# A change to a kernel

A Trainium2 kernel in Tile for eight cores. Each change is traced through the code before it is run; then its result is given, and at the end why.

## The inputs

From the reference program:

~~~python
kernel_name = 'mk_sandwich_d1_jaxref_r2_2a031b'
~~~

The reference program's inputs, by name, type and shape, before any split over the cores:

~~~text
L0_attn_x: bfloat16 [4, 2048, 512]
L0_attn_Wq: bfloat16 [512, 512]
L0_attn_bq: bfloat16 [512]
L0_attn_Wk: bfloat16 [512, 512]
L0_attn_bk: bfloat16 [512]
L0_attn_Wv: bfloat16 [512, 512]
L0_attn_bv: bfloat16 [512]
L0_attn_Wo: bfloat16 [512, 512]
L0_attn_bo: bfloat16 [512]
L0_ffn_weight: bfloat16 [512, 512]
L0_ffn_bias: bfloat16 [512]
L0_ffn_so_conv_w: bfloat16 [128, 4]
L0_ffn_so_conv_b: bfloat16 [128]
L0_ffn_so_gamma: bfloat16 [128]
L0_ffn_so_beta: bfloat16 [128]
L0_ffn_so_lin_w: bfloat16 [512, 128]
L0_ffn_so_lin_b: bfloat16 [512]
L0_ffn_si_conv_w: bfloat16 [128, 4]
L0_ffn_si_conv_b: bfloat16 [128]
L0_ffn_si_gamma: bfloat16 [128]
L0_ffn_si_beta: bfloat16 [128]
L0_ffn_si_lin_w: bfloat16 [512, 128]
L0_ffn_si_lin_b: bfloat16 [512]
~~~

## The kernel

This version passes the check below. Lines that stand in the diff are not repeated here, as marked.

~~~python
from contextlib import ExitStack
import ml_dtypes
import numpy as np
from concourse import bass, mybir
from concourse.libnrt import ArmIdentity
from concourse.kernels.custom_comms.operand import get_peer_info
F32 = mybir.dt.float32
BF = mybir.dt.bfloat16
ACT = mybir.ActivationFunctionType
ALU = mybir.AluOpType
AX = mybir.AxisListType
POOL = mybir.EngineType.Pool
# ... lines 13 to 18 stand in the diff
    peer = _PHYS[arm.logical - arm.logical % 8 + rank]
    return get_peer_info(arm.pa, peer.pa)
def input_shard_spec():
    return {"L0_attn_x": (("core_a", "core_b"), None, None)}
def kernel(tc, ins, outs):
    nc = tc.nc
    out = outs[0]
    bf16 = ml_dtypes.bfloat16
    pid = nc.sync.partition_id()
    half = pid % 2
    ident_np = np.eye(128, dtype=np.float32)
    tri = np.where(np.arange(128)[None, :] > np.arange(128)[:, None], -100.0, 0.0)
    masks_np = np.zeros((2, 128, 256), np.float32)
# ... lines 32 to 38 stand in the diff
        cp = st.enter_context(tc.tile_pool(name="const", bufs=1))
        ps = st.enter_context(tc.psum_pool(name="ps", bufs=1))
        wk = st.enter_context(tc.tile_pool(name="wk", bufs=2))
        dp = st.enter_context(tc.tile_pool(name="dp", bufs=1, space=bass.MemoryType.DRAM))
        def pe_bank(tag, bufs, dt=F32):
            return ps.tile([128, 512 if dt == F32 else 1024], dt, tag=tag, bufs=bufs, name=tag)
        E = lambda: pe_bank("e", 4)
        A = lambda: pe_bank("acc", 2)
        TP = lambda: pe_bank("tp", 2, BF)
        xin = ins["L0_attn_x"]
        xv = xin[0].rearrange("(i two p) d -> p i two d", two=2, p=128)
        xall = cp.tile([128, NT, D], BF, name="xall")
# ... lines 51 to 66 stand in the diff
                out=biases[:, 4 * i : 4 * i + 4], in_=ins[f"L0_attn_{n}"].rearrange("(c p) -> p c", p=128),
                allow_slow_non_contiguous=True,
            )
        wv_t = wload(nc.sync, "L0_attn_Wv")
        wo_t = wload(nc.sync, "L0_attn_Wo")
        bo_bc = cp.tile([128, D], BF, name="bo_bc")
        nc.sync.dma_start(out=bo_bc[:], in_=ins["L0_attn_bo"][:].partition_broadcast(128))
# ... lines 74 to 85 stand in the diff
            mv = wk.tile([128, 1, 2], F32, tag="mv1", bufs=4, name="mv1")
            nc.vector.bn_stats(bs[:], src)
            nc.vector.bn_aggr(mv[:, 0, :], bs[:])
            return mv
        kO = [cp.tile([128, 4, 512], BF, name=f"kO{g}") for g in range(2)]
        kX = [cp.tile([128, 4, 512], BF, name=f"kX{g}") for g in range(2)]
        vO = [cp.tile([128, 4, D], BF, name=f"vO{g}") for g in range(2)]
        vX = [cp.tile([128, 4, D], BF, name=f"vX{g}") for g in range(2)]
        qT = [cp.tile([128, 4, 512], BF, name=f"qT{g}") for g in range(2)]
        xnT = [cp.tile([128, 4, 512], BF, tag=f"xnT{g}", name=f"xnT{g}") for g in range(2)]
        gath = [dp.tile([8, 128, D], BF, name=f"gath{j}") for j in range(NT)]
        stats = cp.tile([128, 8, 36], F32, name="stats")
        cc = st.enter_context(
            tc.collective(
                replica_groups=GROUP, sems=5 + NT,
# ... lines 101 to 108 stand in the diff
                nc.scalar.activation(dst[:, m, :], p[:], ACT.Relu, bias=bias[:, m : m + 1], scale=scl)
        def value(g, vT):
            for t in range(4):
                p = A()
                for c in range(4):
                    nc.tensor.matmul(p[:], vT[:, c, t * 128 : (t + 1) * 128], wo_t[:, c, :], start=c == 0, stop=c == 3)
                nc.vector.tensor_tensor(vO[g][:, t, :], p[:], bo_bc[:], ALU.add)
        def send(sem, dst, src):
            for arm in tc.SwitchCoreId([POOL], n=128):
                to = route(arm, (arm.logical % 8) ^ 1)
                cc.remote_dma(
# ... lines 120 to 148 stand in the diff
        full = cp.tile([128, NT, D], BF, name="full")
        stat = cp.tile([128, 2, 18], F32, name="stat")
        pts = {}
        def banks_of(j):
            n0, n1 = min(j + 1, 4), max(j - 3, 0)
            lo = [(0, 0, n0), (1, 0, n0)]
            hi = [(0, 1, n1), (1, 1, n1)]
            out_ = [lo] if n0 <= 2 else [[lo[0]], [lo[1]]]
            if n1:
                out_ += [hi] if n1 <= 2 else [[hi[0]], [hi[1]]]
            return out_
        def scores(j):
            plan = banks_of(j)
            pm = wk.tile([128, 4], F32, tag="pm", bufs=3, name="pm")
            banks = []
            for b, parts in enumerate(plan):
                e = E()
                w = 0
                for ox, g, n in parts:
                    kt = (kX if ox else kO)[g]
                    diag = 4 * g + n - 1 == j
                    for c in range(4):
                        nc.tensor.matmul(
                            e[:, w : w + n * 128], qT[j // 4][:, c, (j % 4) * 128 : (j % 4 + 1) * 128], kt[:, c, 0 : n * 128],
                            start=c == 0, stop=c == 3 and not diag,
                        )
                    w += n * 128
                    if diag:
                        nc.tensor.matmul(e[:, w - 128 : w], ident100, mask[:, ox * 128 : ox * 128 + 128], start=False, stop=True)
                nc.vector.tensor_reduce(pm[:, b : b + 1], e[:, 0:w], AX.X, ALU.max)
                banks.append((e, w))
            nb = len(plan)
            nm = wk.tile([128, 1], F32, tag="nm", bufs=3, name="nm")
            nc.vector.tensor_reduce(nm[:], pm[:, 0:nb], AX.X, ALU.max, negate=True)
            pr = wk.tile([128, 2048], BF, tag="pr", bufs=2, name="pr")
            sm = wk.tile([128, 4], F32, tag="sm", bufs=3, name="sm")
            w0 = 0
            for b, (e, w) in enumerate(banks):
                nc.scalar.activation(pr[:, w0 : w0 + w], e[:, 0:w], ACT.Exp, bias=nm[:], scale=1.0, accum_out=sm[:, b : b + 1])
                w0 += w
            rs = wk.tile([128, 1], F32, tag="rs", bufs=3, name="rs")
            nc.vector.tensor_reduce(rs[:], sm[:, 0:nb], AX.X, ALU.add)
            nc.vector.reciprocal(rs[:], rs[:])
            pts[j] = (pr, rs)
        def attend(j):
            pr, rs = pts.pop(j)
            blocks = [(ox, g, t) for parts in banks_of(j) for ox, g, n in parts for t in range(n)]
            nblk = len(blocks)
            pT = wk.tile([128, 16, 128], BF, tag="pT", bufs=2, name="pT")
            for b0 in range(0, nblk, 8):
                n = min(8, nblk - b0)
                tp = TP()
                for i in range(n):
                    nc.tensor.transpose(tp[:, i * 128 : (i + 1) * 128], pr[:, (b0 + i) * 128 : (b0 + i + 1) * 128], ident)
                src = tp[:, 0 : n * 128].rearrange("p (n k) -> p n k", k=128)
                nc.vector.tensor_copy(pT[:, b0 : b0 + n, :], src)
# ... lines 205 to 219 stand in the diff
                nc.tensor.transpose(tp[:, c * 128 : (c + 1) * 128], x2[:, j, c * 128 : (c + 1) * 128], ident)
            nc.scalar.copy(x2T[j // 4][:, :, (j % 4) * 128 : (j % 4 + 1) * 128], tp[:, 0:512].rearrange("p (c n) -> p c n", c=4))
        def conv(k, j0, j1):
            n = (j1 - j0) * 128
            at = (j0 % 4) * 128
            for b in range(2):
                p = A()
                for c in range(4):
# ... lines 228 to 243 stand in the diff
        proj(wq_t, 0, qT[0], bqs, scale)
        send(cc.sems[1], vX[0], vO[0])
        w_t = wload(nc.sync, "L0_ffn_weight")
        rows = cp.tile([1, 3, D], BF, name="rows")
        for i, n in enumerate(["L0_ffn_so_lin_b", "L0_ffn_si_lin_b", "L0_ffn_bias"]):
            nc.sync.dma_start(out=rows[:, i, :], in_=ins[n][:].unsqueeze(0))
        ones = cp.tile([1, 128], BF, name="ones")
        nc.vector.memset(ones[:], 1.0)
        small = cp.tile([128, 2, 6], BF, name="small")
        small_f = cp.tile([128, 2, 6], F32, name="small_f")
        lws = cp.tile([128, 2, 4, 128], BF, name="lws")
        band = [cp.tile([128, 4, 128], BF, name=f"band{b}") for b in range(2)]
        linT = [cp.tile([128, D], BF, name=f"linT{b}") for b in range(2)]
        for i, b in enumerate(("so", "si")):
            for at, n, name in (
                (0, 4, ins[f"L0_ffn_{b}_conv_w"].rearrange("g f -> (g f)").rearrange("(c p) -> p c", p=128)),
                (4, 1, ins[f"L0_ffn_{b}_gamma"].rearrange("(c p) -> p c", p=128)),
                (5, 1, ins[f"L0_ffn_{b}_beta"].rearrange("(c p) -> p c", p=128)),
            ):
                nc.sync.dma_start(out=small[:, i, at : at + n], in_=name, allow_slow_non_contiguous=True)
            nc.sync.dma_start(out=lws[:, i], in_=ins[f"L0_ffn_{b}_lin_w"].rearrange("(c p) g -> p c g", p=128))
        def ffn_weights():
            nc.gpsimd.tensor_copy(small_f[:], small[:])
            for i in range(2):
                nc.gpsimd.memset(band[i][:], 0.0)
                for c in range(4):
                    nc.gpsimd.tensor_scalar(band[i][:, c, 32 * c : 32 * c + 32], sel, small_f[:, i, c : c + 1], None, ALU.mult)
                tp = TP()
                for c in range(4):
                    nc.tensor.transpose(tp[:, c * 128 : (c + 1) * 128], lws[:, i, c, :], ident)
                nc.scalar.copy(linT[i][:], tp[:, 0:512])
        proj(wk_t, 1, kO[1], bk, 1.0)
        cc.wait_inc(cc.sems[0], 16, acquire=[kX[0][:]])
        cc.wait_inc(cc.sems[1], 16, acquire=[vX[0][:]])
        scores(0)
        vT1 = wk.tile([128, 4, 512], BF, tag="vT", bufs=1, name="vT1")
# ... lines 280 to 301 stand in the diff
                scores(j + 1)
            if j > 4:
                turn(j - 2)
            else:
# ... lines 306 to 331 stand in the diff
        nc.vector.tensor_tensor(sc[:], r[:], small_f[:, :, 4], ALU.mult)
# ... lines 333 to 388 stand in the diff
            dg = wk.tile([128, 128], BF, tag="dg", bufs=6, name="dg")
# ... lines 390 to 438 stand in the diff
                    gath[j][:], ob[:], remote_sem=cc.sems[5 + j], repeat="R p f -> S R p f"
                )
            else:
                nc.sync.dma_start(out=outv[j, 0, 0 : 128 * D].rearrange("(p d) -> p d", d=D), in_=ob[:])
        def ship(j):
            for arm in tc.SwitchCoreId([POOL], n=128):
                rank = arm.logical % 8
                if rank:
                    to = route(arm, 0)
                    cc.remote_dma(
                        gath[j][rank], obs[j][:], remote_sem=cc.sems[5 + j], pid=to.peer_pid,
                        routing_id=to.peer_routing_id, dma_engine_mask=to.peer_dma_mask,
                    )
        def deliver(j):
            gv = gath[j][:].rearrange("(b h) p d -> b (h p d)", h=2)
            if j < NT - 1:
                cc.wait_inc(cc.sems[5 + j], incs[j], acquire=[gath[j][:]])
                nc.sync.dma_start(out=outv[j], in_=gv, cond=is0)
                return
            for arm in tc.SwitchCoreId([POOL], n=128):
                if arm.logical % 8 == 0:
                    n = sum(
                        bin(get_peer_info(_PHYS[arm.logical + r].pa, arm.pa).peer_dma_mask).count("1") for r in range(1, 8)
                    )
                    cc.wait_inc(cc.sems[5 + j], n, acquire=[gath[j][:]])
            nc.sync.dma_start(out=outv[j, 1:4], in_=gv[1:4], cond=is0)
            nc.sync.dma_start(out=outv[j, 0:1, 128 * D :], in_=gv[0:1, 128 * D :], cond=is0)
# ... lines 466 to 555 stand in the diff
~~~

## The check

Each version is built for the chip and then run in the instruction-level simulator with its race detector on. The run must end, and the outputs must be finite and agree with the reference within bounds. A version can fail by a data race, a semaphore race, a deadlock, NaN or inf, wrong values, a read of memory that it has not written, or a refusal by the build. The simulator fills memory that was never written with NaN and refuses most reads of bytes that still belong to an earlier tile. Tile gives a tile its slot at its first write; tiles of one tag take their slots in the order in which the code first writes them, while other ready work may be reordered; a deadlock over slots is found when the kernel is built.

## Change 1, to the kernel above

~~~diff
--- before.py
+++ after.py
@@ -13,6 +13,9 @@
 GROUP = [list(range(8))]
 D = 512
 EPS = 1e-5
+STEEP = 2.0**60
+NUDGE = 2.0**-23
+DEPTH = -(2.0**50)
 NT = 8
 _PHYS = {ArmIdentity(k, n=128).logical: ArmIdentity(k, n=128) for k in range(128)}
 def route(arm, rank):
@@ -32,7 +35,7 @@
     masks_np[:, :, :128] = tri
     masks_np[0, :, 128:] = -100.0
     sel_np = (np.arange(32)[None, :] == (np.arange(128)[:, None] // 4)).astype(np.float32)
-    const_np = np.concatenate([ident_np, 100.0 * ident_np, sel_np], axis=1).astype(bf16)
+    const_np = np.concatenate([ident_np, 100.0 * ident_np, DEPTH * ident_np, sel_np], axis=1).astype(bf16)
     const_d = nc.inline_tensor(const_np)
     masks_d = nc.inline_tensor(masks_np.astype(bf16))
     with ExitStack() as st:
@@ -51,16 +54,17 @@
         for i, n in ((0, 1), (1, 1), (2, 2), (4, 2), (6, 2)):
             sl = slice(i, i + n)
             nc.sync.dma_start(out=xall[:, sl, :].unsqueeze(2), in_=xv[:, sl, bass.ds(half, 1), :])
-        const = cp.tile([128, 288], BF, name="constt")
+        const = cp.tile([128, 416], BF, name="constt")
         nc.scalar.dma_start(out=const[:], in_=const_d[:])
         ident = const[:, 0:128]
         ident100 = const[:, 128:256]
-        sel = const[:, 256:288]
+        deep = const[:, 256:384]
+        sel = const[:, 384:416]
         def wload(eng, name):
             t = cp.tile([128, 4, D], BF, tag=name, name=name)
             eng.dma_start(out=t[:], in_=ins[name].rearrange("(c p) d -> p c d", p=128))
             return t
-        wk_t = wload(nc.scalar, "L0_attn_Wk")
+        wk_t = wload(nc.sync, "L0_attn_Wk")
         biases = cp.tile([128, 12], BF, name="biases")
         for i, n in enumerate(("bk", "bv", "bq")):
             nc.sync.dma_start(
@@ -74,12 +78,9 @@
         wq_t = wload(nc.sync, "L0_attn_Wq")
         mask = cp.tile([128, 256], BF, name="mask")
         nc.sync.dma_start(out=mask[:], in_=masks_d[bass.ds(half, 1), :, :].rearrange("a p k -> (a p) k"))
-        mhalf = cp.tile([128, 16], F32, name="mhalf")
-        nc.gpsimd.memset(mhalf[:], -0.5)
         def rstd_of(mv, n):
             r = wk.tile([128, n], F32, tag=f"rstd{n}", bufs=4, name="rstd")
-            nc.vector.tensor_scalar(r[:], mv[:, :, 1], EPS, None, ALU.add)
-            nc.gpsimd.tensor_tensor(r[:], r[:], mhalf[:, 0:n], ALU.pow)
+            nc.gpsimd.tensor_scalar(r[:], mv[:, :, 1], EPS, -0.5, ALU.add, ALU.pow)
             return r
         def moments(src):
             bs = wk.tile([128, 6], F32, tag="bs", bufs=4, name="bs")
@@ -101,8 +102,8 @@
                 shared_outs=[t[:] for t in (*kX, *vX, stats, *gath)],
             )
         )
-        def proj(wt, g, dst, bias, scl):
-            for m in range(4):
+        def proj(wt, g, dst, bias, scl, ms=range(4)):
+            for m in ms:
                 p = E()
                 for c in range(4):
                     nc.tensor.matmul(p[:], wt[:, c, m * 128 : (m + 1) * 128], xnT[g][:, c, :], start=c == 0, stop=c == 3)
@@ -120,29 +121,54 @@
                     dst[:], src[:], remote_sem=sem, pid=to.peer_pid, routing_id=to.peer_routing_id,
                     dma_engine_mask=to.peer_dma_mask,
                 )
+        xst = cp.tile([128, NT, 9], F32, name="xst")
+        def stats_of(s):
+            nc.vector.bn_stats(xst[:, s, 0:6], xall[:, s, :])
+        def aggr_of(s):
+            nc.vector.bn_aggr(xst[:, s, 6:8], xst[:, s, 0:6])
+        def rstd_in(s, n=1):
+            nc.gpsimd.tensor_scalar(xst[:, s : s + n, 8], xst[:, s : s + n, 7], EPS, -0.5, ALU.add, ALU.pow)
+        xns = {}
         def normalize(s):
-            st8 = wk.tile([128, 10], F32, tag="ln0", bufs=3, name="st8")
-            nc.vector.bn_stats(st8[:, 0:6], xall[:, s, :])
-            nc.vector.bn_aggr(st8[:, 6:8], st8[:, 0:6])
-            nc.vector.tensor_scalar(st8[:, 8:9], st8[:, 7:8], EPS, None, ALU.add)
-            nc.gpsimd.tensor_tensor(st8[:, 9:10], st8[:, 8:9], mhalf[:, 0:1], ALU.pow)
-            xn = wk.tile([128, D], BF, tag="xn", bufs=4, name="xn")
-            nc.vector.tensor_scalar(xn[:], xall[:, s, :], st8[:, 6:7], st8[:, 9:10], ALU.subtract, ALU.mult)
-            tp = TP()
+            xns[s] = wk.tile([128, D], BF, tag="xn", bufs=4, name="xn")
+            nc.vector.tensor_scalar(xns[s][:], xall[:, s, :], xst[:, s, 6:7], xst[:, s, 8:9], ALU.subtract, ALU.mult)
+        def flip(s):
+            xn, tp = xns.pop(s), TP()
             for c in range(4):
                 nc.tensor.transpose(tp[:, c * 128 : (c + 1) * 128], xn[:, c * 128 : (c + 1) * 128], ident)
             nc.scalar.copy(
                 xnT[s // 4][:, :, (s % 4) * 128 : (s % 4 + 1) * 128], tp[:, 0:512].rearrange("p (c n) -> p c n", c=4)
             )
-        with tc.high_priority():
-            for s in range(4):
-                normalize(s)
+        start = tc.manual_schedule(
+            engines={nc.vector.engine, nc.gpsimd.engine, nc.tensor.engine, nc.scalar.engine}
+        )
+        start.__enter__()
+        spin = pe_bank("tp", 2)
+        for _ in range(9):
+            nc.tensor.matmul(spin[:, 0:416], ident, const[:], start=True, stop=True)
+        stats_of(0)
+        stats_of(1)
+        aggr_of(0)
+        rstd_in(0)
+        stats_of(2)
+        aggr_of(1)
+        rstd_in(1)
+        stats_of(3)
+        aggr_of(2)
+        normalize(0)
+        flip(0)
+        aggr_of(3)
+        rstd_in(2, 2)
+        normalize(1)
+        flip(1)
+        normalize(2)
+        flip(2)
+        normalize(3)
+        flip(3)
         bias_f = cp.tile([128, 12], F32, name="bias_f")
         scale = 1.0 / float(np.sqrt(np.float32(D)))
         nc.gpsimd.tensor_copy(bias_f[:, 0:8], biases[:, 0:8])
         nc.gpsimd.tensor_scalar(bias_f[:, 8:12], biases[:, 8:12], scale, None, ALU.mult)
-        for s in range(4, NT):
-            normalize(s)
         bk, bv, bqs = bias_f[:, 0:4], bias_f[:, 4:8], bias_f[:, 8:12]
         x1 = cp.tile([128, NT, D], F32, name="x1")
         x2 = cp.tile([128, NT, D], BF, name="x2")
@@ -205,15 +231,43 @@
             y = A()
             for b, (ox, g, t) in enumerate(blocks):
                 nc.tensor.matmul(y[:], pT[:, b, :], (vX if ox else vO)[g][:, t, :], start=b == 0, stop=b == nblk - 1)
+            return y, rs
+        def settle(j, y, rs):
             o = wk.tile([128, D], F32, tag="o", bufs=2, name="o")
             nc.scalar.activation(o[:], y[:], ACT.Relu, scale=rs[:])
             mv = moments(o[:])
             r = rstd_of(mv, 1)
             nc.vector.tensor_scalar(o[:], o[:], mv[:, 0, 0:1], r[:], ALU.subtract, ALU.mult)
-            (nc.vector if j == NT - 1 else nc.gpsimd).tensor_tensor(x1[:, j, :], o[:], xall[:, j, :], ALU.add)
+            nc.gpsimd.tensor_tensor(x1[:, j, :], o[:], xall[:, j, :], ALU.add)
             mv2 = moments(x1[:, j, :])
             r2 = rstd_of(mv2, 1)
             nc.vector.tensor_scalar(x2[:, j, :], x1[:, j, :], mv2[:, 0, 0:1], r2[:], ALU.subtract, ALU.mult)
+        def settle_last(j, y, rs, between):
+            o = wk.tile([128, D], F32, tag="o", bufs=2, name="o")
+            nc.scalar.activation(o[:], y[:], ACT.Relu, scale=rs[:])
+            mv = wk.tile([128, 2], F32, tag="mvl", bufs=1, name="mvl")
+            bs = wk.tile([128, 6], F32, tag="bs", bufs=4, name="bs")
+            tn = wk.tile([128, 8], F32, tag="tn", bufs=1, name="tn")
+            mx, vx = xst[:, j, 6:7], xst[:, j, 7:8]
+            nc.vector.bn_stats(bs[:], o[:])
+            prod = wk.tile([128, D], BF, tag="prod", bufs=1, name="prod")
+            nc.vector.bn_aggr(mv[:], bs[:])
+            r = rstd_of(mv[:].unsqueeze(1), 1)
+            nc.vector.tensor_tensor_reduce(prod[:], o[:], xall[:, j, :], 2.0 / D, 0.0, ALU.mult, ALU.add, tn[:, 0:1])
+            nc.vector.tensor_scalar(tn[:, 1:2], mv[:, 0:1], mx, 2.0, ALU.mult, ALU.mult)
+            nc.vector.tensor_scalar(tn[:, 4:5], vx, EPS, None, ALU.add)
+            nc.vector.tensor_tensor(tn[:, 2:3], tn[:, 0:1], tn[:, 1:2], ALU.subtract)
+            nc.vector.scalar_tensor_tensor(tn[:, 3:4], mv[:, 1:2], r[:], tn[:, 2:3], ALU.mult, ALU.add)
+            nc.vector.tensor_tensor(tn[:, 6:7], mv[:, 0:1], r[:], ALU.mult)
+            nc.vector.scalar_tensor_tensor(tn[:, 5:6], tn[:, 3:4], r[:], tn[:, 4:5], ALU.mult, ALU.add)
+            r2 = wk.tile([128, 1], F32, tag="rstd1", bufs=4, name="r2")
+            nc.gpsimd.tensor_scalar(r2[:], tn[:, 5:6], -0.5, None, ALU.pow)
+            nc.vector.tensor_tensor(tn[:, 7:8], tn[:, 6:7], mx, ALU.add)
+            x1r = wk.tile([128, D], F32, tag="x1r", bufs=1, name="x1r")
+            nc.vector.scalar_tensor_tensor(x1r[:], o[:], r[:], xall[:, j, :], ALU.mult, ALU.add)
+            between()
+            nc.vector.tensor_scalar(x2[:, j, :], x1r[:], tn[:, 7:8], r2[:], ALU.subtract, ALU.mult)
+            nc.gpsimd.tensor_scalar(x1[:, j, :], x1r[:], tn[:, 6:7], None, ALU.subtract)
         def turn(j):
             tp = TP()
             for c in range(4):
@@ -228,16 +282,32 @@
                     nc.tensor.matmul(p[:, 0:n], band[b][:, c, :], x2T[j0 // 4][:, c, at : at + n], start=c == 0, stop=c == 3)
                 nc.vector.bn_stats(stat[:, b, k * 6 : k * 6 + 6], p[:, 0:n])
                 nc.scalar.copy(xc[b][:, j0 * 128 : j1 * 128], p[:, 0:n])
-        def dense(j, on_act):
+        def dense(j, on_act, parts=2):
             p = A()
-            for c in range(4):
-                nc.tensor.matmul(p[:], x2T[j // 4][:, c, (j % 4) * 128 : (j % 4 + 1) * 128], w_t[:, c, :], start=c == 0, stop=c == 3)
-            if on_act:
-                nc.scalar.copy(full[:, j, :], p[:])
-            else:
-                nc.vector.tensor_copy(full[:, j, :], p[:])
+            def mm(cs):
+                for c in cs:
+                    nc.tensor.matmul(
+                        p[:], x2T[j // 4][:, c, (j % 4) * 128 : (j % 4 + 1) * 128], w_t[:, c, :], start=c == 0, stop=c == 3
+                    )
+            def finish():
+                mm((2, 3))
+                if on_act:
+                    nc.scalar.copy(full[:, j, :], p[:])
+                else:
+                    nc.vector.tensor_copy(full[:, j, :], p[:])
+            mm((0, 1))
+            if parts == 2:
+                finish()
+            return finish
         vT = [wk.tile([128, 4, 512], BF, tag="vT", bufs=1, name="vT") for g in range(1)]
-        proj(wk_t, 0, kO[0], bk, 1.0)
+        for m in range(4):
+            proj(wk_t, 0, kO[0], bk, 1.0, (m,))
+            stats_of(4 + m)
+            aggr_of(4 + m)
+            rstd_in(4 + m)
+            normalize(4 + m)
+            flip(4 + m)
+        start.__exit__(None, None, None)
         proj(wv_t, 0, vT[0], bv, 1.0)
         send(cc.sems[0], kX[0], kO[0])
         value(0, vT[0])
@@ -280,22 +350,22 @@
         proj(wv_t, 1, vT1, bv, 1.0)
         send(cc.sems[2], kX[1], kO[1])
         scores(1)
-        attend(0)
+        settle(0, *attend(0))
         value(1, vT1)
         send(cc.sems[3], vX[1], vO[1])
         scores(2)
-        attend(1)
+        settle(1, *attend(1))
         proj(wq_t, 1, qT[1], bqs, scale)
         x2T = [cp.tile([128, 4, 512], BF, tag=f"xnT{g}", name=f"x2T{g}") for g in range(2)]
         xc = [cp.tile([128, 1024], F32, tag=("L0_attn_Wv", "L0_attn_Wq")[b], name=f"xc{b}") for b in range(2)]
         scores(3)
-        attend(2)
+        settle(2, *attend(2))
         cc.wait_inc(cc.sems[2], 16, acquire=[kX[1][:]])
         cc.wait_inc(cc.sems[3], 16, acquire=[vX[1][:]])
         ffn_weights()
         turn(0)
         scores(4)
-        attend(3)
+        settle(3, *attend(3))
         turn(1)
         for j in range(4, NT):
             if j + 1 < NT:
@@ -306,26 +376,35 @@
                 turn(2)
             if j == 5:
                 conv(0, 0, 4)
-            attend(j)
-        turn(6)
-        conv(1, 4, 7)
+            last = attend(j)
+            if j < NT - 1:
+                settle(j, *last)
         fixed = tc.manual_schedule(engines={nc.vector.engine, nc.scalar.engine, nc.gpsimd.engine, nc.tensor.engine, nc.sync.engine})
         fixed.__enter__()
+        def between():
+            dense(0, True)
+            turn(6)
+            dense(1, True)
+            conv(1, 4, 7)
+        settle_last(NT - 1, *last, between)
         turn(7)
+        rest2 = dense(2, True, 1)
         conv(2, 7, 8)
+        rest2()
         inc = cc.remote_dma_broadcast_einops(
             stats[:], stat[:].rearrange("p b s -> p (b s)"), remote_sem=cc.sems[4], repeat="R p f -> S p R f"
         )
         cc.wait_inc(cc.sems[4], inc, acquire=[stats[:]])
         warm = wk.tile([128, 1], F32, tag="warm", bufs=1, name="warm")
         nc.scalar.activation(warm[:], stat[:, 1, 17:18], ACT.Gelu)
-        for j in range(3):
+        for j in range(3, 6):
             dense(j, True)
         mvs = wk.tile([128, 2, 2], F32, tag="mvs", bufs=1, name="mvs")
+        flat = wk.tile([128, 2, 144], F32, tag="flat", bufs=1, name="flat")
         for b in range(2):
-            flat = wk.tile([128, 144], F32, tag="flat", name="flat")
-            nc.vector.tensor_copy(flat[:].rearrange("p (r s) -> p r s", s=18), stats[:, :, b * 18 : b * 18 + 18])
-            nc.vector.bn_aggr(mvs[:, b, :], flat[:])
+            nc.vector.tensor_copy(flat[:, b, :].rearrange("p (r s) -> p r s", s=18), stats[:, :, b * 18 : b * 18 + 18])
+        for b in range(2):
+            nc.vector.bn_aggr(mvs[:, b, :], flat[:, b, :])
         r = rstd_of(mvs, 2)
         sc = wk.tile([128, 2], F32, tag="sc", bufs=1, name="sc")
         bi = wk.tile([128, 2], F32, tag="bi", bufs=1, name="bi")
@@ -333,56 +412,71 @@
         nc.vector.tensor_tensor(bi[:], mvs[:, :, 0], sc[:], ALU.mult)
         nc.vector.tensor_tensor(bi[:], small_f[:, :, 5], bi[:], ALU.subtract)
         xaT = [cp.tile([128, 1024], BF, name=f"xa{b}") for b in range(2)]
-        def activate(hf, b):
-            cols = slice(hf * 512, (hf + 1) * 512)
+        def activate(cols, b):
             nc.scalar.activation(xaT[b][:, cols], xc[b][:, cols], ACT.Gelu, bias=bi[:, b : b + 1], scale=sc[:, b : b + 1])
-        for hf in range(2):
-            for b in range(2):
-                activate(hf, b)
+        dense(6, False)
+        for cols in (slice(0, 256), slice(256, 1024)):
+            for b in (1, 0):
+                activate(cols, b)
         outv = out.rearrange("b (j r) d -> j b (r d)", r=256)
         is0 = pid == 0
         units, tiles, obs, incs = {}, {}, {}, {}
+        def of(u):
+            return u // 2, 1 - u % 2
         def logits(u):
-            j, b = u // 2, u % 2
+            j, b = of(u)
             lp = E()
             nc.tensor.matmul(lp[:], xaT[b][:, j * 128 : (j + 1) * 128], linT[b][:], start=True, stop=False)
             nc.tensor.matmul(lp[:], ones[:], rows[:, b, :], start=False, stop=True)
-            units[u] = lp
-        def peak(u):
-            lp = units[u]
-            m8 = wk.tile([128, 8], F32, tag="m8", bufs=10, name="m8")
-            nc.vector.max(m8[:], lp[:])
-            units[u] = dict(lp=lp, left=lp, m8=m8)
-        def begin(u, whole):
-            unit = units[u]
-            lp, m8 = unit["lp"], unit["m8"]
-            nm = wk.tile([128, 1], F32, tag="fnm", bufs=6, name="fnm")
-            nc.vector.tensor_scalar(nm[:], m8[:, 0:1], -1.0, None, ALU.mult)
-            if whole:
-                e8 = wk.tile([128, 8], F32, tag="m8", bufs=10, name="e8")
-                nc.scalar.activation(e8[:], m8[:], ACT.Exp, bias=nm[:])
-            e = wk.tile([128, D], F32, tag="ex", bufs=6, name="ex")
-            sm = wk.tile([128, 1], F32, tag="fsm", bufs=6, name="fsm")
-            nc.scalar.activation(e[:], lp[:], ACT.Exp, bias=nm[:], accum_out=sm[:])
-            unit.update(e=e, sm=sm, nm=nm)
-            if whole:
-                unit.update(left=e, m8=e8)
-        def replace(u):
-            unit = units[u]
-            left = wk.tile([128, D], F32, tag="left", bufs=6, name="left")
-            nc.vector.match_replace(left[:], unit["m8"][:], unit["left"][:], -1.0 if u else -3.0e38)
-            unit["left"] = left
+            units[u] = dict(lp=lp, left=lp)
         def largest(u):
             m8 = wk.tile([128, 8], F32, tag="m8", bufs=10, name="m8")
             nc.vector.max(m8[:], units[u]["left"][:])
             units[u]["m8"] = m8
+        def negate(u):
+            nm = wk.tile([128, 1], F32, tag="fnm", bufs=6, name="fnm")
+            nc.vector.tensor_scalar(nm[:], units[u]["m8"][:, 0:1], -1.0, None, ALU.mult)
+            units[u]["nm"] = nm
+        def begin(u):
+            unit = units[u]
+            e = wk.tile([128, D], F32, tag="ex", bufs=6, name="ex")
+            sm = wk.tile([128, 1], F32, tag="fsm", bufs=6, name="fsm")
+            nc.scalar.activation(e[:], unit["lp"][:], ACT.Exp, bias=unit["nm"][:], accum_out=sm[:])
+            unit.update(e=e, sm=sm)
+        def cut_a(u):
+            cut = wk.tile([128, 2], F32, tag="cut", bufs=6, name="cut")
+            nc.vector.tensor_scalar(cut[:, 0:1], units[u]["m8"][:, 7:8], -STEEP * (1.0 - NUDGE), 2.0**20, ALU.mult, ALU.add)
+            units[u]["cut"] = cut
+        def cut_b(u):
+            cut = units[u]["cut"]
+            nc.vector.scalar_tensor_tensor(
+                cut[:, 1:2], units[u]["m8"][:, 7:8], -STEEP * (1.0 + NUDGE), cut[:, 0:1], ALU.mult, ALU.max
+            )
+        def mark(u):
+            sg = wk.tile([128, D], BF, tag="sg", bufs=6, name="mk")
+            nc.scalar.activation(sg[:], units[u]["lp"][:], ACT.Relu, bias=units[u]["cut"][:, 1:2], scale=STEEP)
+            units[u]["mark"] = sg
+        def knock(u):
+            j, b = of(u)
+            left = pe_bank("tp", 2)
+            nc.tensor.matmul(left[:], xaT[b][:, j * 128 : (j + 1) * 128], linT[b][:], start=True, stop=False)
+            nc.tensor.matmul(left[:], ones[:], rows[:, b, :], start=False, stop=False)
+            nc.tensor.matmul(left[:], deep, units[u]["mark"][:], start=False, stop=True)
+            units[u]["left"] = left
+        def replace(u):
+            unit = units[u]
+            left = wk.tile([128, D], F32, tag="left", bufs=6, name="left")
+            nc.vector.match_replace(left[:], unit["m8"][:], unit["left"][:], -3.0e38)
+            unit["left"] = left
         def strip(u):
             unit = units[u]
-            sg = wk.tile([128, D], BF, tag="sg", bufs=4, name="sg")
-            nc.scalar.activation(sg[:], unit["left"][:], ACT.Sign, bias=unit["m8"][:, 7:8], scale=-1.0)
+            soft = wk.tile([128, 1], F32, tag="soft", bufs=4, name="soft")
+            nc.scalar.activation(soft[:], unit["m8"][:, 7:8], ACT.Exp, bias=unit["nm"][:])
+            sg = wk.tile([128, D], BF, tag="sg", bufs=6, name="sg")
+            nc.scalar.activation(sg[:], unit["e"][:], ACT.Sign, bias=soft[:], scale=-1.0)
             rest = wk.tile([128, D], F32, tag="left", bufs=6, name="rest")
-            nc.gpsimd.tensor_tensor(rest[:], unit["left"][:], sg[:], ALU.mult)
-            unit["left"] = rest
+            nc.gpsimd.tensor_tensor(rest[:], unit["e"][:], sg[:], ALU.mult)
+            unit.update(left=rest, soft=True)
         def weigh(u):
             rc = wk.tile([128, 1], F32, tag="rc", bufs=3, name="rc")
             nc.vector.reciprocal(rc[:], units[u]["sm"][:])
@@ -390,49 +484,67 @@
             nc.scalar.activation(dg[:], ident, ACT.Copy, scale=rc[:])
             units[u]["dg"] = dg
         def gate(u):
-            j, b = u // 2, u % 2
+            j, b = of(u)
             exg = wk.tile([128, D], BF, tag="exg", bufs=4, name="exg")
             nc.gpsimd.tensor_tensor(exg[:], units[u]["e"][:], (x2 if b else full)[:, j, :], ALU.mult)
             units[u]["exg"] = exg
-        def close(u):
+        def close(u, src="e"):
             unit = units[u]
-            if u < 1:
-                top = wk.tile([128, 8], F32, tag="m8", bufs=10, name="top")
-                nc.scalar.activation(top[:], unit["m8"][:], ACT.Exp, bias=unit["nm"][:])
-                unit["m8"] = top
+            thr = unit["m8"]
+            if src == "e" and "soft" not in unit:
+                thr = wk.tile([128, 8], F32, tag="m8", bufs=10, name="thr")
+                nc.scalar.activation(thr[:], unit["m8"][:], ACT.Exp, bias=unit["nm"][:])
             gk = wk.tile([128, D], BF, tag="gk", bufs=5, name="gk")
-            nc.vector.scalar_tensor_tensor(gk[:], unit["e"][:], unit["m8"][:, 7:8], unit["exg"][:], ALU.is_ge, ALU.mult)
+            nc.vector.scalar_tensor_tensor(gk[:], unit[src][:], thr[:, 7:8], unit["exg"][:], ALU.is_ge, ALU.mult)
             units[u] = gk, unit["dg"]
         def sparse(j):
-            gi, dgi = units[2 * j + 1]
-            tp = pe_bank("tp", 2)
+            gi, dgi = units[2 * j]
+            tp = E()
             for c in range(4):
                 nc.tensor.matmul(tp[:, c * 128 : (c + 1) * 128], gi[:, c * 128 : (c + 1) * 128], dgi[:], start=True, stop=True)
             xsT = wk.tile([128, D], BF, tag="xsT", bufs=2, name="xsT")
             nc.scalar.copy(xsT[:], tp[:])
-            units[2 * j + 1] = xsT
+            units[2 * j] = xsT
         def combine(j):
-            (go, dgo), xsT = units.pop(2 * j), units.pop(2 * j + 1)
+            xsT = units.pop(2 * j)
             o = A()
             nc.tensor.matmul(o[:], ones[:], rows[:, 2, :], start=True, stop=False)
-            nc.tensor.matmul(o[:], dgo[:], go[:], start=False, stop=False)
             for c in range(4):
-                nc.tensor.matmul(o[:], xsT[:, c * 128 : (c + 1) * 128], w_t[:, c, :], start=False, stop=c == 3)
+                nc.tensor.matmul(o[:], xsT[:, c * 128 : (c + 1) * 128], w_t[:, c, :], start=False, stop=False)
             tiles[j] = o
+        def complete(j):
+            go, dgo = units.pop(2 * j + 1)
+            nc.tensor.matmul(tiles[j][:], dgo[:], go[:], start=False, stop=True)
         def norm(j):
-            mv = moments(tiles[j][:])
-            tiles[j] = tiles[j], mv, rstd_of(mv, 1)
-        def scale_out(j):
+            bs = wk.tile([128, 6], F32, tag="bs", bufs=4, name="bs")
+            nc.vector.bn_stats(bs[:], tiles[j][:])
+            tiles[j] = tiles[j], bs
+        def norm_more(j):
+            o, bs = tiles[j]
+            mv = wk.tile([128, 1, 2], F32, tag="mv1", bufs=4, name="mv1")
+            nc.vector.bn_aggr(mv[:, 0, :], bs[:])
+            tiles[j] = o, mv, rstd_of(mv, 1)
+        def shift(j):
             o, mv, r = tiles[j]
             nb = wk.tile([128, 1], F32, tag="nb", bufs=3, name="nb")
             nc.vector.scalar_tensor_tensor(nb[:], mv[:, 0, 0:1], -1.0, r[:], ALU.mult, ALU.mult)
+            tiles[j] = o, mv, r, nb
+        def scale_out(j, last=False):
+            o, mv, r, nb = tiles[j]
             y = wk.tile([128, D], F32, tag="o", bufs=2, name="y")
-            nc.scalar.activation(y[:], o[:], ACT.Identity, bias=nb[:], scale=r[:])
+            n = D // 2 if last else D
+            nc.scalar.activation(y[:, 0:n], o[:, 0:n], ACT.Identity, bias=nb[:], scale=r[:])
+            if last:
+                nc.vector.tensor_scalar(y[:, n:], o[:, n:], mv[:, 0, 0:1], r[:], ALU.subtract, ALU.mult)
             tiles[j] = y
-        def residual(j):
+        def residual(j, eng):
             ob = wk.tile([128, D], BF, tag="ob", bufs=4, name="ob")
-            eng = nc.vector if j >= NT - 2 else nc.gpsimd
-            eng.tensor_tensor(ob[:], tiles.pop(j)[:], x1[:, j, :], ALU.add)
+            y, n = tiles.pop(j), D // 2
+            if j == NT - 1:
+                for sl in (slice(n, D), slice(0, n)):
+                    eng.tensor_tensor(ob[:, sl], y[:, sl], x1[:, j, sl], ALU.add)
+            else:
+                eng.tensor_tensor(ob[:], y[:], x1[:, j, :], ALU.add)
             obs[j] = ob
             if j < NT - 1:
                 incs[j] = cc.remote_dma_broadcast_einops(
@@ -466,90 +578,93 @@
         nu = 2 * NT
         logits(0)
         logits(1)
+        dense(7, False)
         logits(2)
-        peak(0)
+        largest(0)
+        negate(0)
         replace(0)
-        begin(0, False)
-        peak(1)
-        begin(1, True)
+        largest(1)
+        cut_a(1)
+        negate(1)
+        cut_b(1)
+        mark(1)
+        knock(1)
         largest(0)
+        begin(0)
+        begin(1)
         replace(0)
-        peak(2)
-        begin(2, True)
+        gate(0)
         largest(0)
+        weigh(0)
         replace(0)
-        weigh(0)
-        gate(0)
-        replace(1)
-        largest(0)
-        largest(1)
-        strip(1)
-        weigh(1)
-        close(0)
-        logits(3)
-        for t in range(3, nu):
-            j = (t - 4) // 2
-            if t > 3:
-                largest(t - 3)
-            if t > 5 and t % 2 == 0:
-                scale_out(j - 1)
-            if t > 3:
-                close(t - 3)
-            largest(t - 2)
-            gate(t - 2)
-            if t > 6 and t % 2:
-                residual(j - 1)
-                if j > 1:
-                    deliver(j - 2)
-            strip(t - 2)
-            if t % 2 == 0:
-                sparse(j)
-            replace(t - 1)
-            weigh(t - 1)
-            if t > 4 and t % 2:
-                norm(j)
-            largest(t - 1)
-            if t % 2 == 0:
-                combine(j)
-            strip(t - 1)
-            peak(t)
-            begin(t, True)
+        for t in range(2, nu):
+            a, b, c, odd, j = t, t - 1, t - 2, t % 2, t // 2
+            if odd:
+                sparse(j - 1)
             if t + 1 < nu:
                 logits(t + 1)
-            if t % 2 == 0 and t // 2 + 1 < NT:
-                dense(t // 2 + 1, True)
-        a, b, c, j = nu - 3, nu - 2, nu - 1, NT - 1
+            if not odd and t > 5:
+                scale_out(j - 3)
+                residual(j - 3, nc.gpsimd)
+                if j > 3:
+                    deliver(j - 4)
+            gate(b)
+            largest(b)
+            largest(a)
+            cut_a(b)
+            negate(a)
+            cut_b(b)
+            cut_a(a)
+            mark(b)
+            knock(b)
+            if odd:
+                combine(j - 1)
+            largest(c)
+            cut_b(a)
+            mark(a)
+            knock(a)
+            begin(a)
+            if not odd and t > 3:
+                norm(j - 2)
+            largest(b)
+            if not odd and t > 3:
+                norm_more(j - 2)
+            strip(b)
+            close(c)
+            if odd:
+                complete(j - 1)
+            weigh(b)
+            if odd and t > 4:
+                shift(j - 2)
+        b, c, j = nu - 1, nu - 2, NT - 1
         gate(b)
-        gate(c)
-        largest(a)
         scale_out(j - 2)
+        residual(j - 2, nc.gpsimd)
         deliver(j - 3)
         largest(b)
-        close(a)
-        residual(j - 2)
-        sparse(j - 1)
-        weigh(c)
-        replace(c)
+        norm(j - 1)
         replace(b)
-        combine(j - 1)
+        norm_more(j - 1)
+        weigh(b)
         largest(c)
         largest(b)
-        replace(c)
-        close(b)
-        largest(c)
-        norm(j - 1)
-        replace(c)
-        scale_out(j - 1)
-        largest(c)
         close(c)
         sparse(j)
-        residual(j - 1)
+        combine(j)
+        replace(b)
+        shift(j - 1)
+        scale_out(j - 1)
+        largest(b)
+        close(b, "lp")
+        complete(j)
+        residual(j - 1, nc.vector)
         deliver(j - 2)
-        combine(j)
         norm(j)
-        scale_out(j)
+        norm_more(j)
+        shift(j)
+        scale_out(j, True)
         deliver(j - 1)
-        residual(j)
+        residual(j, nc.vector)
         fixed.__exit__(None, None, None)
         ship(NT - 1)
         deliver(NT - 1)
~~~

### Trace

1. Hunks in order.
 - STEEP, NUDGE and DEPTH appear; `const` grows to 416 columns with `deep`; `wk_t` loads on sync.
 - `mhalf` goes; `rstd_of` becomes one two-op Pool `tensor_scalar` with pow.
 - `proj` takes `ms`; the input layernorm splits into `xst`, `normalize` and `flip` under a manual schedule; `spin` uses tag tp.
 - `attend` returns `(y, rs)`; `settle`, `settle_last` (tags mvl, tn, prod, x1r) and a two-part `dense` are new.
 - `flat` becomes [128,2,144]; activation columns become 0:256 and 256:1024.
 - The final loop is rewritten: `cut`, `mark`, `knock` (tag tp), `strip` on `e`, `of(u)` swapping branches, `sparse` on tag e, `combine`/`complete` split, a new order.

2. Start block. `spin` is [128,512] F32, one bank. Its matmul writes 416 columns from `ident` and `const`, each with `start=True`; nobody reads it, so the slot frees after the ninth. `DEPTH * ident` holds -2^50 and zeros, finite in bf16. `flip` then uses two tp slots, each freed by `scalar.copy`.

3. Is each `xst` field written before it is read? `normalize(0)` follows `aggr_of(0)` and `rstd_in(0)`. `rstd_in(2, 2)` follows `aggr_of(2)` and `aggr_of(3)`, and precedes `normalize(2)`. Slots 4 to 7 run stats, aggr, rstd, normalize, flip within each m. The order is sound. `bias_f` on Pool waits only for a DMA, and sync is outside this schedule.

4. `settle_last`. With x1 = (o-mu)r + x, the variance is var·r² + 2cov·r + vx. tn0 is 2/D·Σox, tn1 is 2·mu·mx, tn2 their difference, tn3 = var·r + tn2, tn5 = tn3·r + (vx+EPS), r2 = tn5^-0.5. The mean of `x1r` = o·r + x is mu·r + mx = tn7, and x1 = x1r - tn6. The algebra holds. `prod` is bf16, but the sum goes to F32 `tn[:, 0:1]`.

5. Do the acc slots (2) deadlock in `between` and after? `y` frees at the Relu, before `dense(0)`'s copy. `rest2 = dense(2, True, 1)` holds one slot across `conv(2, 7, 8)`, whose two tiles come in turn: b=0 frees after `bn_stats` and `scalar.copy`, and b=1 takes the freed slot. Slots come from a free pool, so b=1 need not wait for dense 2. The partial sum is alone in its bank, so no other `first_mm` clears its bits; the Trainium skill's PSUM page makes that clearing per bank and quadrant.

6. Vector order there: `conv(1,4,7)` statistics come before the last x2; they need turn(4), turn(5) and turn(6), whose x2 rows came from earlier `settle` calls. No cycle.

7. Unit counts. Unit 0 does largest and replace three times, then `largest(c)` at t=2: 32 values. Unit 1: largest(1), mark and knock, largest(b) gives 16; knock(b), largest(b) gives 24; `strip`, then largest(c) at t=3 gives 32. Unit 15: largest(a), knock, then largest, replace, largest, replace, largest: 32. Unit 14 is stripped at t=15 and takes its fourth largest in the tail.

8. Can `mark` or `knock` overflow or miss? For m>0 the bias is about -2^60·m(1-2^-23)+2^20, so lp=m gives a positive mark; for m<0 the max picks 2^60·|m|(1+2^-23), again positive. Logits of ordinary size give marks near 2^65; times -2^50 that is 2^115, finite. An unmarked column adds zero, so `left` equals `lp`. A neighbour one ulp below the cut could be marked too, a rare slip of one entry.

9. `strip`: `sg` = Sign(soft - e) with `soft` from the same Exp and bias, so selected entries become negative or zero. `soft` in the unit makes `close` use the e-space m8. `close(15, "lp")` compares lp with logit-space m8; consistent.

10. tp slots in the loop (2). t=2: left1 is read by largest(b), then knock(b) and knock(a). t=3: left2 is live, and left1's second tile was last read at t=2 by largest(b), because `strip` moved `left` to SBUF. knock(b) has a free slot and knock(a=3) takes left2's, released by largest(b). t=15 is the same, and the tail copies unit 15 to SBUF by `replace(b)`.

11. Tag e (4). At t=3: lp3, sparse(0), logits(4); lp2 was last read by begin(2) at t=2. In the tail lp15 is live with sparse(7). Tag acc: combine(0) at t=3, combine(1) at t=5, scale_out(0) at t=6, combine(2) at t=7. Tail: tiles 5 and 6 live, scale_out(5) precedes combine(7). All fit.

12. Order at a middle trip, t=6: PE does logits(7), knock(5), knock(6). knock(5) needs mark(5) on ACT, needing cut_b(5) on DVE after largest(5); none waits on later PE work. At t=7 combine(2) needs xsT from the earlier copy in sparse(2); complete(2) waits for close(5), earlier on DVE. norm(2) comes at t=8. No wait points backwards.

13. `units` types: close(0) at t=2, sparse(0) at t=3; close(1) precedes complete(0). `full` at 7 is written by dense(7, False) before gate(15). shift(5) at t=15 precedes scale_out(5). Deliveries run 0 to 3 in the loop, then 4 to 7, each after its residual.

14. Last `scale_out` has ACT and DVE on one PSUM tile; `Tile` serializes same-bank pairs within a tensor. The halves of y and ob are disjoint.

15. SBUF bytes per partition. Const: xall 8192, constt 832, five weights 20480, biases 32, bo_bc 1024, mask 512, twelve 4096 tiles 49152, stats 1152, xst 288, bias_f 64, x1 16384, x2 8192, full 8192, stat 160, rows 3072, ones 256, small and small_f 96, lws/band/linT 6144, xaT 4096: 128320. xc shares Wv and Wq.
 Work: xn 4096, pr 8192, pT 8192, o 4096, vT 4096, ex 12288, left 12288, sg 6144, exg 4096, gk 5120, xsT 2048, ob 4096, dg 1536, x1r and prod 3072, flat 1152, small tags about 2304: 82816.
 Total 211136, against about 208 KiB. It fits, narrowly.

16. Engine legality: Pool operands (`e`, `sg`, `x1r`, `xst`) are all SBUF; `gk` with `lp` has one PSUM tensor input. PSUM is 4+2+2 banks.

17. Weighing. No fault is found. The riskiest access is the knocked `left` in two tp slots, closed by `unit.update(left=rest, soft=True)`. Residual doubts are the margin of about 1,700 bytes, `tensor_tensor_reduce`, and rare near-ties. The forecast is a pass.

Verdict before the run: it passes the check (chance of passing: 77 in 100).

### Result

The version was refused by the build.

~~~text
AssertionError: tensor_scalar on nc.gpsimd: op0=add and op1=pow must each be one of bypass, add, subtract, mult, max, min, is_equal, is_gt, is_ge, is_le, is_lt, the Pool engine's TENSOR_SCALAR op set (neuron-cc: NCC_IXCG966 "Instruction engine check failed (Pool)"; a bit-vector op pair is a Vector-engine-only form there, NCC_IBIR766). not_equal and the bit-vector ops run on nc.vector.tensor_scalar; divide, pow, mod and abs_max on neither engine's tensor_scalar
~~~

## Trying a fix

The message refuses a `tensor_scalar` on `nc.gpsimd` with `op0=add` and `op1=pow`; `pow` is in neither engine's `tensor_scalar` set. It names no line. The pair stands in `rstd_in` and in `rstd_of`, and `rstd_in(0)` is called first among the printed lines. The change set this off by folding the add and the `tensor_tensor` power against `mhalf` into one instruction. In `settle_last`, the line writing `r2` has the same slip with `pow` as its first operation.

A repair has to supply the power in a form that builds. The passing kernel takes it by `nc.gpsimd.tensor_tensor` with a tile of -0.5, so `mhalf` returns and all three places use it. Moving the folded form to `nc.vector` would be refused too. The adds stay on Pool, as the change intended.

~~~diff
--- before.py
+++ after.py
@@ -79,7 +79,10 @@
         mask = cp.tile([128, 256], BF, name="mask")
         nc.sync.dma_start(out=mask[:], in_=masks_d[bass.ds(half, 1), :, :].rearrange("a p k -> (a p) k"))
+        mhalf = cp.tile([128, 16], F32, name="mhalf")
+        nc.gpsimd.memset(mhalf[:], -0.5)
         def rstd_of(mv, n):
             r = wk.tile([128, n], F32, tag=f"rstd{n}", bufs=4, name="rstd")
-            nc.gpsimd.tensor_scalar(r[:], mv[:, :, 1], EPS, -0.5, ALU.add, ALU.pow)
+            nc.gpsimd.tensor_scalar(r[:], mv[:, :, 1], EPS, None, ALU.add)
+            nc.gpsimd.tensor_tensor(r[:], r[:], mhalf[:, 0:n], ALU.pow)
             return r
         def moments(src):
@@ -128,5 +131,6 @@
             nc.vector.bn_aggr(xst[:, s, 6:8], xst[:, s, 0:6])
         def rstd_in(s, n=1):
-            nc.gpsimd.tensor_scalar(xst[:, s : s + n, 8], xst[:, s : s + n, 7], EPS, -0.5, ALU.add, ALU.pow)
+            nc.gpsimd.tensor_scalar(xst[:, s : s + n, 8], xst[:, s : s + n, 7], EPS, None, ALU.add)
+            nc.gpsimd.tensor_tensor(xst[:, s : s + n, 8], xst[:, s : s + n, 8], mhalf[:, 0:n], ALU.pow)
         xns = {}
         def normalize(s):
@@ -262,5 +266,5 @@
             nc.vector.scalar_tensor_tensor(tn[:, 5:6], tn[:, 3:4], r[:], tn[:, 4:5], ALU.mult, ALU.add)
             r2 = wk.tile([128, 1], F32, tag="rstd1", bufs=4, name="r2")
-            nc.gpsimd.tensor_scalar(r2[:], tn[:, 5:6], -0.5, None, ALU.pow)
+            nc.gpsimd.tensor_tensor(r2[:], tn[:, 5:6], mhalf[:, 0:1], ALU.pow)
             nc.vector.tensor_tensor(tn[:, 7:8], tn[:, 6:7], mx, ALU.add)
             x1r = wk.tile([128, D], F32, tag="x1r", bufs=1, name="x1r")
~~~

No printed `tensor_scalar` keeps `pow`, and every power takes the form the passing kernel built with. The widest use reads two of the sixteen columns of `mhalf`, which is filled before the manual schedule opens. The tile adds 64 bytes per partition against a traced margin of about 1,700. The refusal stopped the build early, so a second fault may still show: `tensor_tensor_reduce`, the space total, or the order and slots of the rewritten final loop. A pass is somewhat more likely than not. Chance of passing: 66 in 100.

The patched version passed the check.

The run confirms that the build takes these three power sites in the new form and that no second fault follows; the patched version was not run on a chip. The patch cures the fault for the check: the refused op pair is gone and the arithmetic is kept. It gives up the fused instruction in `rstd_of` and `rstd_in`, and brings `mhalf` back. The two adds could also stand on `nc.vector`, as before change 1. No run tested a hunk alone.

## Why change 1 failed

An ALU op is legal per instruction form and per engine, and the build's message is the source of that rule. Before change 1 a Vector `tensor_scalar` did only the add of `EPS`, and the power went through a Pool `tensor_tensor`, so no `tensor_scalar` ever carried it. The site in `settle_last` was not reported by itself, but the same rule forbids it.

On a chip. The build refuses this version, so no program exists and nothing reaches a chip.

The trace in hindsight. Step 16 went wrong. It reads "Engine legality: Pool operands (`e`, `sg`, `x1r`, `xst`) are all SBUF", and checked only the memory of the operands, never the ops. Step 1 had even noted "one two-op Pool `tensor_scalar` with pow", and step 3 ordered `rstd_in` without asking whether Pool takes that op there. Step 4 did the same with r2 = tn5^-0.5.

The diff held the warning: the removed lines kept `ALU.pow` in a `tensor_tensor`, fed by a whole tile `mhalf` filled with -0.5 just to supply the exponent. Such a tile is odd if a scalar exponent were allowed, and no printed line of the passing kernel uses `pow` in `tensor_scalar`. That is a hint, while the op list itself comes from the build's message.

Step 11 is wrong that lp2 "was last read by begin(2) at t=2": `mark(b)` at t=3 still reads `units[2]["lp"]`. So lp2, lp3, the tile of `sparse(0)` and the one of `logits(4)` can be live together, which the four slots of tag e just hold. The patched version leaves that loop as it was and passed. Step 17's "No fault is found" fell with step 16; its doubts named `tensor_tensor_reduce`, the space margin and near-ties, but not `pow`.

To carry over. When a change fuses two instructions or moves an op into another instruction form, check each ALU op against what that form accepts on that engine, not only where its operands lie. By the message `tensor_scalar` refuses `pow` on Pool and on Vector alike, while a Pool `tensor_tensor` with an exponent tile passed here.
